# A change to a kernel

A Trainium2 kernel in raw Bass. Each change is traced through the code before it is run; then its result is given, and at the end why.

## The inputs

The reference program's inputs, by name, type and shape:

~~~text
x: float32 [32, 32, 128]
itok_B_0_63: int32 [32]
itok_B_0_2: int32 [32]
itok_B_0_7: int32 [32]
L0_cond_W: float32 [64, 128, 128]
L0_cond_b: float32 [64, 128]
L1_cond_W1: float32 [128, 32]
L1_cond_b1: float32 [32]
L1_cond_v: float32 [32]
L2_cond_weight: float32 [8, 128, 128]
L2_cond_bias: float32 [8, 128]
L3_cond_wi: float32 [512, 128]
L3_cond_wo: float32 [128, 512]
L3_cond_common_wi_a: float32 [16, 128]
L3_cond_common_wi_b: float32 [512, 16]
L3_cond_common_wo_a: float32 [16, 512]
L3_cond_common_wo_b: float32 [128, 16]
L3_cond_experts_wi_a: float32 [8, 16, 128]
L3_cond_experts_wi_b: float32 [8, 512, 16]
L3_cond_experts_wo_a: float32 [8, 16, 512]
L3_cond_experts_wo_b: float32 [8, 128, 16]
~~~

## The kernel

This version passes the check below.

~~~python
from contextlib import ExitStack
import concourse.bass as bass
from concourse import mybir
F32 = mybir.dt.float32
F32R = mybir.dt.float32r
I32 = mybir.dt.int32
BF16 = mybir.dt.bfloat16
ALU = mybir.AluOpType
ACT = mybir.ActivationFunctionType
AX_X = mybir.AxisListType.X
P = 128
ALPHA = 2.0
NEG_INF = -1e30
CONSTS = (("ident", P), ("quad", P), ("dist", 32), ("own", 32), ("krow", 1), ("prow", 1))
def build_program(nc, x, ids, consts, W0, bias, w1, W2_t, wi_side, wo_side, common, out):
    B, S, D = x.shape
    NCAT = W0.shape[0]
    A = w1.shape[1] - 2
    E = W2_t.shape[1]
    R = common.shape[0]
    F = common.shape[1] // 2 - D
    Q = P // S
    NT = B // Q
    NG = NT // 2
    GB = 2 * Q
    HT = NT // 2
    HB = B // 2
    HN = HT * P
    NC = F // P
    assert D == P and S == 32 and A == 32 and E * R == P and HN == 512 and NT == 8 and NC == 4
    KB = NCAT + E
    CAT, TYPE, EXPERT = (slice(n * B, n * B + B) for n in range(3))
    PG = 3
    SG = GB - PG
    with ExitStack() as ctx:
        def sb(name, shape, dt=F32):
            return ctx.enter_context(nc.sbuf_tensor(name, shape, dt))
        def sem(name):
            return ctx.enter_context(nc.semaphore(name))
        bank = [ctx.enter_context(nc.psum_tensor(f"bank{i}", [P, 512], F32)) for i in range(8)]
        MIX = [bank[2], bank[3], bank[7], bank[2]]
        MIX2 = [bank[2], bank[3], bank[3], bank[2]]
        TURN1 = [bank[0], bank[1], bank[5], bank[1]]
        TURN = [bank[0], bank[1], bank[0], bank[1]]
        LOW2, OUT = bank[3], bank[4]
        RING = [bank[5], bank[6], bank[7]]
        consts_sb = sb("consts_sb", [P, sum(n for _, n in CONSTS)])
        cols, at = {}, 0
        for name, n in CONSTS:
            cols[name] = consts_sb[:, at:at + n]
            at += n
        ident = cols["ident"]
        quad = cols["quad"].rearrange("p (q s) -> p q s", q=Q)
        dist, own = cols["dist"], cols["own"]
        krow, prow = cols["krow"], cols["prow"]
        ids_sb = sb("ids_sb", [P, 3 * B], I32)
        ids_f = sb("ids_f", [P, 3 * B])
        oh_idf = sb("oh_idf", [KB, B])
        onehot = sb("onehot", [KB, NT, Q, S])
        ty_own = sb("ty_own", [P, NT, Q])
        ty = sb("ty", [P, NT])
        is_ty = sb("is_ty", [P, 3, NT])
        hide_sign = sb("hide_sign", [P, NT])
        hide_side = sb("hide_side", [P, NT, S])
        hide_own = sb("hide_own", [P, NT, S])
        hidden = sb("hidden", [P, NT, S])
        n_hidden = sb("n_hidden", [P, NT])
        cnt = sb("cnt", [P, NT])
        ex_off = sb("ex_off", [P, B])
        ex_le = sb("ex_le", [P, B])
        ex_mask = sb("ex_mask", [P, B])
        warm = sb("warm", [1, 1])
        busy = sb("busy", [P, 512], BF16)
        bias_rows = sb("bias_rows", [KB, 2 * D])
        w0_sb = sb("w0_sb", [P, B, D])
        w1_sb = sb("w1_sb", [P, A + 2])
        v_blocks = sb("v_blocks", [P, Q, S])
        w2_t = sb("w2_t", [P, E, D])
        w2_sel = sb("w2_sel", [P, B, D])
        wi_side_sb = sb("wi_side_sb", [P, 2 * F + 2 * P])
        wo_side_sb = sb("wo_side_sb", [P, 2 * F])
        common_sb = sb("common_sb", [R, 2 * F + 2 * D])
        cwi_a, cwi_b = common_sb[:, 0:D], common_sb[:, D:D + F]
        cwo_a, cwo_b = common_sb[:, D + F:D + 2 * F], common_sb[:, D + 2 * F:]
        wi_sum = sb("wi_sum", [P, F])
        wo_sum = sb("wo_sum", [P, F])
        wide = {"wi": wi_sum[:, :], "ewi_b": wi_side_sb[:, F:2 * F], "small": wi_side_sb[:, 2 * F:],
                "wo": wo_sum[:, :], "ewo_a": wo_side_sb[:, F:2 * F]}
        split = {w: (sb(w + "_hi", [P, a.shape[1]], F32R), sb(w + "_lo", [P, a.shape[1]], F32R))
                 for w, a in wide.items()}
        x0 = sb("x0", [P, NT, D])
        x0_t = sb("x0_t", [P, NT, P])
        x1 = sb("x1", [P, NT, D + 2])
        x1_t = sb("x1_t", [P, NT, P])
        attn = sb("attn", [P, NT, S])
        scores = sb("scores", [P, NT, S])
        top = sb("top", [P, NT])
        below = sb("below", [P, NT, S])
        below_t = sb("below_t", [P, NT, S])
        probs_t = sb("probs_t", [P, NT, S])
        probs_b = sb("probs_b", [P, NT, Q, S])
        den = sb("den", [P, NT])
        rden = sb("rden", [P, NT])
        x2 = sb("x2", [P, NT, D])
        x2_t = sb("x2_t", [P, NT, P])
        x3 = sb("x3", [P, NT, D])
        x3_hi = sb("x3_hi", [P, NT * P], F32R)
        x3_lo = sb("x3_lo", [P, NT * P], F32R)
        low = [[sb(f"low{k}{h}", [P, HN]) for h in range(2)] for k in range(2)]
        low_hi = [[sb(f"low{k}_hi{h}", [P, HN], F32R) for h in range(2)] for k in range(2)]
        low_lo = [[sb(f"low{k}_lo{h}", [P, HN], F32R) for h in range(2)] for k in range(2)]
        hid_hi = [sb(f"hid_hi{c}", [P, HN], F32R) for c in range(NC)]
        hid_lo = [sb(f"hid_lo{c}", [P, HN], F32R) for c in range(NC)]
        mlp_t = [sb(f"mlp_t{h}", [P, HN]) for h in range(2)]
        out_sb = sb("out_sb", [P, NT, D])
        x_in = [sem(f"x_in{h}") for h in range(2)]
        w0_in = [sem(f"w0_in{g}") for g in range(NG)]
        w0_in_pool = [sem(f"w0_in_pool{g}") for g in range(NG)]
        ids_in, consts_in, w1_in, w2_in, bias_in, wi_in, wo_in, common_in = (sem(n) for n in (
            "ids_in", "consts_in", "w1_in", "w2_in", "bias_in", "wi_in", "wo_in", "common_in"))
        out_done = sem("out_done")
        w2_sel_pool = sem("w2_sel_pool")
        x0_turned, x1_turned, x2_turned, x3_turned = (sem(f"x{k}_turned") for k in range(4))
        wi_common, wo_common = sem("wi_common"), sem("wo_common")
        l0_done, attn_in, scores_done, pooled, l2_done = (sem(n) for n in (
            "l0_done", "attn_in", "scores_done", "pooled", "l2_done"))
        low_done, hid_done, low2_done, mlp_done, mlp_turned = (sem(n) for n in (
            "low_done", "hid_done", "low2_done", "mlp_done", "mlp_turned"))
        x0_t_ready, x1_t_ready, x2_t_ready, x3_hi_ready = (sem(n) for n in (
            "x0_t_ready", "x1_t_ready", "x2_t_ready", "x3_hi_ready"))
        warm_done, w2_sel_act, x0_t_ready_act, attn_ready, exp_ready = (sem(n) for n in (
            "warm_done", "w2_sel_act", "x0_t_ready_act", "attn_ready", "exp_ready"))
        hi_ready = {w: sem(w + "_hi_ready") for w in wide}
        low_hi_ready, hid_hi_ready, low2_hi_ready, mlp_copied = (sem(n) for n in (
            "low_hi_ready", "hid_hi_ready", "low2_hi_ready", "mlp_copied"))
        idf_ready, onehot_ready, ex_step, ex_ready, ty_step, mask_step, ones_ready = (
            sem(n) for n in ("idf_ready", "onehot_ready", "ex_step", "ex_ready", "ty_step", "mask_step",
                             "ones_ready"))
        mask_ready, cnt_step, cnt_ready, v_ready, wi_summed, wo_summed = (sem(n) for n in (
            "mask_ready", "cnt_step", "cnt_ready", "v_ready", "wi_summed", "wo_summed"))
        lo_ready = {w: sem(w + "_lo_ready") for w in wide}
        busy_ready, x1_ready, masked, top_ready, below_ready, below_t_ready = (sem(n) for n in (
            "busy_ready", "x1_ready", "masked", "top_ready", "below_ready", "below_t_ready"))
        probs_ready, den_ready, rden_ready, x2_ready, x3_ready, x3_lo_ready = (sem(n) for n in (
            "probs_ready", "den_ready", "rden_ready", "x2_ready", "x3_ready", "x3_lo_ready"))
        hid_used = sem("hid_used")
        low_m, low_lo_ready, hid_lo_ready, low2_m, low2_lo_ready, out_ready = (sem(n) for n in (
            "low_m", "low_lo_ready", "hid_lo_ready", "low2_m", "low2_lo_ready", "out_ready"))
        def tiles(g):
            return slice(2 * g, 2 * g + 2)
        def group_bank(b, w=P):
            return b[:, 0:2 * w].rearrange("p (t n) -> p t n", t=2)
        x_tok = x.rearrange("b s d -> (b s) d").rearrange("(t p) d -> p t d", p=P)
        out_tok = out.rearrange("b s d -> (b s) d").rearrange("(t p) d -> p t d", p=P)
        def gather_w0(eng, regs, b_first, landed):
            for k, reg in enumerate(regs):
                cat = eng.snap(reg, min_val=0, max_val=NCAT - 1)
                eng.dma_start(w0_sb[:, b_first + k, :], W0[bass.ds(cat, 1), :, :].rearrange("o d h -> (o d) h"))\
                   .then_inc(landed, 16)
        block = ctx.enter_context(nc.Block())
        @block.sync
        def _(sp):
            regs = [[sp.alloc_register(f"sp_cat{g}_{k}") for k in range(SG)] for g in range(2)]
            sp.load(regs[0], ids[0:1, 0:SG])
            gather_w0(sp, regs[0], 0, w0_in[0])
            sp.dma_start(w1_sb[:, :], w1).then_inc(w1_in, 16)
            for g in range(1, NG):
                sp.wait_ge(ids_in, 16)
                sp.load(regs[g % 2], ids_sb[0:1, GB * g:GB * g + SG])
                gather_w0(sp, regs[g % 2], GB * g, w0_in[g])
                if g == 1:
                    sp.dma_start(common_sb[:, :], common).then_inc(common_in, 16)
                    sp.dma_start(w2_t[:, :, :], W2_t).then_inc(w2_in, 16)
                    sp.dma_start(x0[:, HT:NT, :], x_tok[:, HT:NT, :]).then_inc(x_in[1], 16)
                    sp.dma_start(wi_side_sb[:, :], wi_side).then_inc(wi_in, 16)
            sp.dma_start(wo_side_sb[:, :], wo_side).then_inc(wo_in, 16)
            for h in range(2):
                for k in range(2):
                    g = 2 * h + k
                    sp.wait_ge(out_ready, g + 1)
                    sp.dma_start(out_tok[:, tiles(g), :], out_sb[:, tiles(g), :]).then_inc(out_done, 16)
            sp.wait_ge(out_done, 16 * NG)
        @block.gpsimd
        def _(pool):
            regs = [[pool.alloc_register(f"pool_cat{g}_{k}") for k in range(PG)] for g in range(2)]
            pool.load(regs[0], ids[0:1, SG:GB])
            gather_w0(pool, regs[0], SG, w0_in_pool[0])
            pool.wait_ge(ids_in, 16)
            for g in range(1, NG):
                pool.load(regs[g % 2], ids_sb[0:1, GB * g + SG:GB * g + GB])
                gather_w0(pool, regs[g % 2], GB * g + SG, w0_in_pool[g])
            ex_regs = [[pool.alloc_register(f"pool_ex{g}_{k}") for k in range(GB)] for g in range(2)]
            def select_w2(g):
                pool.load(ex_regs[g % 2], ids_sb[0:1, 2 * B + GB * g:2 * B + GB * g + GB])
                for k, reg in enumerate(ex_regs[g % 2], GB * g):
                    e = pool.snap(reg, min_val=0, max_val=E - 1)
                    pool.tensor_copy(w2_sel[:, k, :], w2_t[:, bass.ds(e, 1), :].rearrange("p o n -> p (o n)"))\
                        .then_inc(w2_sel_pool, 1)
            def weight_low(w):
                pool.wait_ge(hi_ready[w], 1)
                pool.tensor_tensor(split[w][1][:, :], wide[w], split[w][0][:, :].bitcast(F32), ALU.subtract)\
                    .then_inc(lo_ready[w], 1)
            pool.wait_ge(w2_in, 16)
            select_w2(1)
            weight_low("wi")
            weight_low("ewi_b")
            select_w2(2)
            weight_low("ewo_a")
            select_w2(3)
            weight_low("wo")
        @block.tensor
        def _(pe):
            def turn_x(src, g, b, done):
                for k in range(2):
                    mm = pe.transpose(b[:, k * P:k * P + P], src[:, 2 * g + k, 0:D], ident)
                mm.then_inc(done, 1)
            def keep_busy(n, b):
                for _ in range(n):
                    pe.matmul(b[:, :], busy[:, 0:P], busy[:, :], start=True, stop=True, skip_group_check=True)
            def turn_x0(h):
                pe.wait_ge(x_in[h], 16)
                for k in range(HT):
                    mm = pe.transpose(bank[5][:, k * P:k * P + P], x0[:, HT * h + k, :], ident)
                mm.then_inc(x0_turned, 1)
            def add_bias(g, b, k):
                for t in range(2):
                    pe.matmul(b[:, t * D:t * D + D], onehot[:, 2 * g + t, :, :].rearrange("k q s -> k (q s)"),
                              bias_rows[:, k * D:k * D + D], start=t == 0, stop=False, skip_group_check=True)
            def rows_times(src_t, w, b, g, done):
                for k in range(2):
                    for q in range(Q):
                        t = 2 * g + k
                        mm = pe.matmul(b[q * S:q * S + S, k * D:k * D + D], src_t[:, t, q * S:q * S + S],
                                       w[:, Q * t + q, :], start=False, stop=True, skip_group_check=True)
                mm.then_inc(done, 1)
            def layer0(g):
                pe.wait_ge(w0_in[g], 16 * SG)
                pe.wait_ge(w0_in_pool[g], 16 * PG)
                pe.wait_ge((x0_t_ready, x0_t_ready_act)[g // 2], 1)
                rows_times(x0_t, w0_sb, MIX[g], g, l0_done)
            def turn_x1(g):
                pe.wait_ge(x1_ready, g + 1)
                turn_x(x1, g, TURN1[g], x1_turned)
            def attn_product(g):
                pe.wait_ge(x1_t_ready, g + 1)
                for q in range(Q):
                    mm = pe.matmul(MIX[g][q * S:q * S + S, 0:2 * S].rearrange("p (t l) -> p t l", t=2),
                                   w1_sb[:, 0:A], x1_t[:, tiles(g), q * S:q * S + S], start=True, stop=True)
                mm.then_inc(attn_in, 1)
            def score_product(g):
                pe.wait_ge(attn_ready, g + 1)
                for q in range(Q):
                    mm = pe.matmul(MIX[g][q * S:q * S + S, 0:2 * S].rearrange("p (t l) -> p t l", t=2),
                                   v_blocks[:, q, :], attn[:, tiles(g), :], start=True, stop=True)
                mm.then_inc(scores_done, 1)
            def pool_rows(g):
                pe.wait_ge(probs_ready, g + 1)
                pe.wait_ge(ones_ready, 1)
                for k in range(2):
                    mm = pe.matmul(MIX[g][:, 256 * k:256 * k + D + 1],
                                   probs_b[:, 2 * g + k, :, :].rearrange("p q j -> p (q j)"),
                                   x1[:, 2 * g + k, 0:D + 1], start=True, stop=True)
                mm.then_inc(pooled, 1)
            def turn_x2(g):
                pe.wait_ge(x2_ready, 2 * (g + 1))
                turn_x(x2, g, TURN[g], x2_turned)
            def layer2(g):
                pe.wait_ge(x2_t_ready, g + 1)
                if g == 0:
                    pe.wait_ge(w2_sel_act, GB)
                else:
                    pe.wait_ge(w2_sel_pool, GB * g)
                rows_times(x2_t, w2_sel, MIX2[g], g, l2_done)
            def turn_x3(g):
                pe.wait_ge(x3_ready, g + 1)
                turn_x(x3, g, TURN[g], x3_turned)
            def three(acc, w, col, hi, lo, first, last):
                w_hi, w_lo = split[w]
                c = slice(col * P, col * P + P)
                pe.matmul(acc, w_hi[:, c], hi, start=first, stop=False, skip_group_check=True)
                pe.matmul(acc, w_hi[:, c], lo, start=False, stop=False, skip_group_check=True)
                return pe.matmul(acc, w_lo[:, c], hi, start=False, stop=last, skip_group_check=True)
            def ring(h, k):
                return RING[(5 * h + k) % 3][:, :]
            def half(a, h):
                return a[:, HN * h:HN * h + HN]
            def wait_ring(h, k):
                n = 5 * h + k - 3
                if n in (0, 5):
                    pe.wait_ge(low_m, n // 5 + 1)
                elif n > 0:
                    pe.wait_ge(hid_lo_ready, n - n // 5)
            def low_rank(h):
                wait_ring(h, 0)
                pe.wait_ge(x3_hi_ready, 2 * (h + 1))
                pe.wait_ge(x3_lo_ready, 2 * (h + 1))
                three(ring(h, 0), "small", 0, half(x3_hi, h), half(x3_lo, h), True, True).then_inc(low_done, 1)
            def hidden_dense(h, c):
                wait_ring(h, c + 1)
                three(ring(h, c + 1), "wi", c, half(x3_hi, h), half(x3_lo, h), True, False)
            def hidden_low(h, c):
                if c == 0:
                    pe.wait_ge(low_hi_ready, h + 1)
                    pe.wait_ge(low_lo_ready, h + 1)
                three(ring(h, c + 1), "ewi_b", c, low_hi[0][h][:, :], low_lo[0][h][:, :], False, True)\
                    .then_inc(hid_done, 1)
            def out_low(h, c):
                pe.wait_ge(hid_hi_ready, 4 * h + c + 1)
                pe.wait_ge(hid_lo_ready, 4 * h + c + 1)
                if c == 0 and h == 1:
                    pe.wait_ge(low2_m, 1)
                mm = three(LOW2[:, :], "ewo_a", c, hid_hi[c][:, :], hid_lo[c][:, :], c == 0, c == NC - 1)
                if c == NC - 1:
                    mm.then_inc(low2_done, 1)
            def out_dense(h, c):
                if c == 0 and h == 1:
                    pe.wait_ge(mlp_copied, 2)
                mm = three(OUT[:, :], "wo", c, hid_hi[c][:, :], hid_lo[c][:, :], c == 0, False)
                mm.then_inc(hid_used, 1)
            def out_expert(h):
                pe.wait_ge(low2_hi_ready, 1 + 2 * h)
                pe.wait_ge(low2_lo_ready, 1 + 2 * h)
                three(OUT[:, :], "small", 1, low_hi[1][h][:, :], low_lo[1][h][:, :], False, True)\
                    .then_inc(mlp_done, 1)
            def turn_mlp(h):
                pe.wait_ge(x3_lo_ready, NG)
                for g in (2 * h, 2 * h + 1):
                    pe.wait_ge(mlp_copied, g + 1)
                    if h == 1:
                        pe.wait_ge(out_ready, g - 1)
                    for k in range(2):
                        t = 2 * (g % 2) + k
                        mm = pe.transpose(TURN[g][:, k * P:k * P + P], mlp_t[h][:, t * P:t * P + P], ident)
                    mm.then_inc(mlp_turned, 1)
            def common_wi(c):
                mm = pe.matmul(bank[6][:, c * P:c * P + P], cwi_a, cwi_b[:, c * P:c * P + P], start=True, stop=True)
                if c == NC - 1:
                    mm.then_inc(wi_common, 1)
            def common_wo(c):
                mm = pe.matmul(bank[4][:, c * P:c * P + P], cwo_a[:, c * P:c * P + P], cwo_b, start=True, stop=True)
                if c == NC - 1:
                    mm.then_inc(wo_common, 1)
            pe.wait_ge(busy_ready, 1)
            keep_busy(8, bank[0])
            pe.wait_ge(consts_in, 16)
            turn_x0(0)
            pe.wait_ge(onehot_ready, 1)
            pe.wait_ge(bias_in, 16)
            add_bias(0, MIX[0], 0)
            add_bias(1, MIX[1], 0)
            keep_busy(3, bank[0])
            layer0(0)
            keep_busy(2, bank[1])
            turn_x1(0)
            keep_busy(1, bank[1])
            pe.wait_ge(w1_in, 16)
            attn_product(0)
            layer0(1)
            score_product(0)
            keep_busy(1, bank[0])
            turn_x1(1)
            pe.wait_ge(common_in, 16)
            for c in range(NC):
                common_wi(c)
            attn_product(1)
            pool_rows(0)
            score_product(1)
            pe.wait_ge(onehot_ready, 2)
            add_bias(2, MIX[2], 0)
            turn_x0(1)
            turn_x2(0)
            add_bias(0, MIX2[0], 1)
            layer2(0)
            pool_rows(1)
            common_wo(0)
            common_wo(1)
            turn_x3(0)
            common_wo(2)
            common_wo(3)
            layer0(2)
            turn_x2(1)
            add_bias(1, MIX2[1], 1)
            pe.wait_ge(x3_ready, 1)
            add_bias(3, MIX[3], 0)
            layer2(1)
            turn_x1(2)
            layer0(3)
            turn_x3(1)
            attn_product(2)
            keep_busy(1, bank[6])
            score_product(2)
            pe.wait_ge(x3_ready, 2)
            add_bias(2, MIX2[2], 1)
            pe.wait_ge(hi_ready["small"], 1)
            pe.wait_ge(lo_ready["small"], 1)
            low_rank(0)
            pe.wait_ge(hi_ready["wi"], 1)
            pe.wait_ge(lo_ready["wi"], 1)
            hidden_dense(0, 0)
            pool_rows(2)
            pe.wait_ge(x3_lo_ready, 2)
            turn_x1(3)
            attn_product(3)
            turn_x2(2)
            hidden_dense(0, 1)
            score_product(3)
            layer2(2)
            hidden_dense(0, 2)
            pe.wait_ge(hi_ready["ewi_b"], 1)
            pe.wait_ge(lo_ready["ewi_b"], 1)
            hidden_low(0, 0)
            turn_x3(2)
            hidden_low(0, 1)
            hidden_low(0, 2)
            pe.wait_ge(hi_ready["ewo_a"], 1)
            pe.wait_ge(lo_ready["ewo_a"], 1)
            out_low(0, 0)
            hidden_dense(0, 3)
            hidden_low(0, 3)
            out_low(0, 1)
            pool_rows(3)
            out_low(0, 2)
            pe.wait_ge(hi_ready["wo"], 1)
            pe.wait_ge(lo_ready["wo"], 1)
            out_dense(0, 0)
            turn_x2(3)
            out_low(0, 3)
            add_bias(3, MIX2[3], 1)
            layer2(3)
            out_dense(0, 1)
            turn_x3(3)
            out_dense(0, 2)
            out_dense(0, 3)
            low_rank(1)
            out_expert(0)
            for c in range(3):
                hidden_dense(1, c)
            for c in range(3):
                hidden_low(1, c)
            turn_mlp(0)
            out_low(1, 0)
            hidden_dense(1, 3)
            hidden_low(1, 3)
            out_low(1, 1)
            out_low(1, 2)
            out_dense(1, 0)
            out_low(1, 3)
            for c in range(1, NC):
                out_dense(1, c)
            out_expert(1)
            turn_mlp(1)
        @block.scalar
        def _(act):
            regs = [act.alloc_register(f"act_ex{k}") for k in range(GB)]
            def copy_turned(dst, b, g, col, turned, ready):
                act.wait_ge(turned, g + 1)
                act.copy(dst[:, tiles(g), :].rearrange("p t n -> p (t n)"), b[:, col:col + 2 * P]).then_inc(ready, 1)
            def select_w2(g):
                for k in range(GB):
                    e = act.snap(regs[GB * g + k], min_val=0, max_val=E - 1)
                    act.copy(w2_sel[:, GB * g + k, :], w2_t[:, bass.ds(e, 1), :].rearrange("p o n -> p (o n)"))\
                       .then_inc(w2_sel_act, 1)
            def copy_x0():
                act.wait_ge(x0_turned, 2)
                act.copy(x0_t[:, HT:NT, :].rearrange("p t n -> p (t n)"), bank[5][:, :]).then_inc(x0_t_ready_act, 1)
            def attn_tanh(g):
                act.wait_ge(attn_in, g + 1)
                act.activation(attn[:, tiles(g), :].rearrange("p t l -> p (t l)"), MIX[g][:, 0:2 * S], ACT.Tanh,
                               bias=w1_sb[:, A:A + 1]).then_inc(attn_ready, 1)
            def exp_scores(g):
                act.wait_ge(below_t_ready, g + 1)
                act.activation(probs_t[:, tiles(g), :].rearrange("p t l -> p (t l)"),
                               below_t[:, tiles(g), :].rearrange("p t l -> p (t l)"), ACT.Exp).then_inc(exp_ready, 1)
            def x3_high(g):
                act.wait_ge(x3_turned, g + 1)
                act.copy(x3_hi[:, 2 * P * g:2 * P * (g + 1)], TURN[g][:, 0:2 * P]).then_inc(x3_hi_ready, 1)
            def weight_high(w):
                act.copy(split[w][0][:, :], wide[w]).then_inc(hi_ready[w], 1)
            def low_high(k, h, m, ready, parts=1):
                for i in range(parts):
                    act.wait_ge(m, h + 1 + i)
                    c = slice(i * HN // parts, (i + 1) * HN // parts)
                    act.copy(low_hi[k][h][:, c], low[k][h][:, c]).then_inc(ready, 1)
            def hidden_high(h, c):
                act.wait_ge(hid_done, 4 * h + c + 1)
                if h == 1:
                    act.wait_ge(hid_used, c + 1)
                act.activation(hid_hi[c][:, :], RING[(5 * h + c + 1) % 3][:, :], ACT.Relu).then_inc(hid_hi_ready, 1)
            def copy_mlp(h):
                act.wait_ge(mlp_done, h + 1)
                for k in range(2):
                    c = slice(2 * P * k, 2 * P * (k + 1))
                    act.copy(mlp_t[h][:, c], OUT[:, c]).then_inc(mlp_copied, 1)
            act.dma_start(ids_sb[:, :], ids.partition_broadcast(P)).then_inc(ids_in, 16)
            act.dma_start(consts_sb[:, :], consts).then_inc(consts_in, 16)
            act.dma_start(x0[:, 0:HT, :], x_tok[:, 0:HT, :]).then_inc(x_in[0], 16)
            act.dma_start(bias_rows[:, :], bias).then_inc(bias_in, 16)
            act.wait_ge(ones_ready, 1)
            act.activation(warm[:, :], x1[0:1, 0, D:D + 1], ACT.Exp).then_inc(warm_done, 1)
            act.wait_ge(ids_in, 16)
            act.load(regs, ids_sb[0:1, 2 * B:2 * B + GB])
            copy_turned(x1_t, TURN1[0], 0, 0, x1_turned, x1_t_ready)
            attn_tanh(0)
            copy_turned(x1_t, TURN1[1], 1, 0, x1_turned, x1_t_ready)
            exp_scores(0)
            attn_tanh(1)
            act.wait_ge(w2_in, 16)
            select_w2(0)
            copy_turned(x2_t, TURN[0], 0, 0, x2_turned, x2_t_ready)
            exp_scores(1)
            copy_x0()
            act.wait_ge(wi_in, 16)
            weight_high("small")
            act.wait_ge(wi_summed, 1)
            weight_high("wi")
            x3_high(0)
            copy_turned(x2_t, TURN[1], 1, 0, x2_turned, x2_t_ready)
            weight_high("ewi_b")
            copy_turned(x1_t, TURN1[2], 2, 0, x1_turned, x1_t_ready)
            x3_high(1)
            attn_tanh(2)
            exp_scores(2)
            act.wait_ge(wo_in, 16)
            weight_high("ewo_a")
            copy_turned(x1_t, TURN1[3], 3, 0, x1_turned, x1_t_ready)
            attn_tanh(3)
            act.wait_ge(wo_summed, 1)
            weight_high("wo")
            copy_turned(x2_t, TURN[2], 2, 0, x2_turned, x2_t_ready)
            low_high(0, 0, low_m, low_hi_ready)
            hidden_high(0, 0)
            x3_high(2)
            hidden_high(0, 1)
            exp_scores(3)
            hidden_high(0, 2)
            hidden_high(0, 3)
            copy_turned(x2_t, TURN[3], 3, 0, x2_turned, x2_t_ready)
            x3_high(3)
            low_high(1, 0, low2_m, low2_hi_ready)
            low_high(0, 1, low_m, low_hi_ready)
            copy_mlp(0)
            for c in range(NC):
                hidden_high(1, c)
            low_high(1, 1, low2_m, low2_hi_ready, parts=2)
            copy_mlp(1)
        @block.vector
        def _(dve):
            def copy_x0():
                dve.wait_ge(x0_turned, 1)
                dve.tensor_copy(x0_t[:, 0:HT, :].rearrange("p t n -> p (t n)"), bank[5][:, :]).then_inc(x0_t_ready, 1)
            def make_x1(g):
                dve.wait_ge(l0_done, g + 1)
                dve.wait_ge(x_in[g // 2], 16)
                dve.tensor_tensor(x1[:, tiles(g), 0:D], group_bank(MIX[g]), x0[:, tiles(g), :], ALU.add)\
                   .then_inc(x1_ready, 1)
            def below_top(g):
                t = tiles(g)
                dve.wait_ge(scores_done, g + 1)
                dve.scalar_tensor_tensor(out=scores[:, t, :], in0=hidden[:, t, :], scalar=NEG_INF,
                                         in1=group_bank(MIX[g], S), op0=ALU.mult, op1=ALU.add).then_inc(masked, 1)
                dve.wait_ge(masked, g + 1)
                dve.tensor_reduce(top[:, t], scores[:, t, :], AX_X, ALU.max).then_inc(top_ready, 1)
                dve.wait_ge(top_ready, g + 1)
                dve.tensor_tensor(below[:, t, :], scores[:, t, :], top[:, t].unsqueeze(2).to_broadcast([P, 2, S]),
                                  ALU.subtract).then_inc(below_ready, 1)
                dve.wait_ge(below_ready, g + 1)
                dve.transpose(below_t[:, t, :].rearrange("p t l -> p (t l)"),
                              below[:, t, :].rearrange("p t l -> p (t l)")).then_inc(below_t_ready, 1)
            def block_probs(g):
                dve.wait_ge(exp_ready, g + 1)
                for k in range(2):
                    ins = dve.tensor_tensor(probs_b[:, 2 * g + k, :, :],
                                            probs_t[:, 2 * g + k, :].unsqueeze(1).to_broadcast([P, Q, S]),
                                            quad[:, :, :], ALU.mult)
                ins.then_inc(probs_ready, 1)
            def make_x2(g):
                t = tiles(g)
                dve.wait_ge(pooled, g + 1)
                dve.tensor_tensor(den[:, t], MIX[g][:, :].rearrange("p (t n) -> p t n", t=2)[:, :, D],
                                  cnt[:, t], ALU.mult).then_inc(den_ready, 1)
                dve.wait_ge(den_ready, g + 1)
                dve.reciprocal(rden[:, t], den[:, t]).then_inc(rden_ready, 1)
                dve.wait_ge(rden_ready, g + 1)
                for k in range(2):
                    dve.scalar_tensor_tensor(out=x2[:, 2 * g + k, :], in0=MIX[g][:, 256 * k:256 * k + D],
                                             scalar=rden[:, 2 * g + k:2 * g + k + 1], in1=x1[:, 2 * g + k, 0:D],
                                             op0=ALU.mult, op1=ALU.add).then_inc(x2_ready, 1)
            def make_x3(g):
                dve.wait_ge(l2_done, g + 1)
                dve.tensor_tensor(x3[:, tiles(g), :], group_bank(MIX2[g]), x2[:, tiles(g), :], ALU.add)\
                   .then_inc(x3_ready, 1)
            def x3_low(g):
                c = slice(2 * P * g, 2 * P * (g + 1))
                dve.wait_ge(x3_hi_ready, g + 1)
                dve.tensor_tensor(x3_lo[:, c], TURN[g][:, 0:2 * P], x3_hi[:, c].bitcast(F32), ALU.subtract)\
                   .then_inc(x3_lo_ready, 1)
            def add_common(w_sum, w_t, b, done, ready):
                dve.wait_ge(done, 1)
                dve.scalar_tensor_tensor(out=w_sum[:, :], in0=b[:, :], scalar=ALPHA, in1=w_t[:, 0:F],
                                         op0=ALU.mult, op1=ALU.add).then_inc(ready, 1)
            def weight_low(w):
                dve.wait_ge(hi_ready[w], 1)
                dve.tensor_tensor(split[w][1][:, :], wide[w], split[w][0][:, :].bitcast(F32), ALU.subtract)\
                   .then_inc(lo_ready[w], 1)
            def mask_low(k, h, b, done, m, parts=1):
                dve.wait_ge(done, h + 1)
                n = HB // parts
                for i in range(parts):
                    c = slice(i * n * S, (i + 1) * n * S)
                    dve.tensor_tensor(low[k][h][:, c].rearrange("p (b s) -> p b s", s=S),
                                      b[:, c].rearrange("p (b s) -> p b s", s=S),
                                      ex_mask[:, HB * h + i * n:HB * h + i * n + n].unsqueeze(2).to_broadcast([P, n, S]),
                                      ALU.mult).then_inc(m, 1)
            def low_low(k, h, hi_ready, ready, parts=1):
                for i in range(parts):
                    dve.wait_ge(hi_ready, h + 1 + i)
                    c = slice(i * HN // parts, (i + 1) * HN // parts)
                    dve.tensor_tensor(low_lo[k][h][:, c], low[k][h][:, c], low_hi[k][h][:, c].bitcast(F32),
                                      ALU.subtract).then_inc(ready, 1)
            def hidden_lo(h, c):
                dve.wait_ge(hid_hi_ready, 4 * h + c + 1)
                dve.scalar_tensor_tensor(out=hid_lo[c][:, :], in0=RING[(5 * h + c + 1) % 3][:, :], scalar=0.0,
                                         in1=hid_hi[c][:, :].bitcast(F32), op0=ALU.max, op1=ALU.subtract)\
                   .then_inc(hid_lo_ready, 1)
            def finish(h):
                for g in (2 * h, 2 * h + 1):
                    dve.wait_ge(mlp_turned, g + 1)
                    dve.tensor_tensor(out_sb[:, tiles(g), :], group_bank(TURN[g]), x3[:, tiles(g), :],
                                      ALU.add).then_inc(out_ready, 1)
            dve.memset(busy[:, :], 0.0).then_inc(busy_ready, 1)
            dve.memset(x1[:, :, D:D + 2], 1.0).then_inc(ones_ready, 1)
            dve.wait_ge(ids_in, 16)
            dve.tensor_copy(oh_idf[0:NCAT, :], ids_sb[0:NCAT, CAT]).then_inc(idf_ready, 1)
            dve.tensor_copy(oh_idf[NCAT:KB, :], ids_sb[NCAT:KB, EXPERT]).then_inc(idf_ready, 1)
            dve.tensor_copy(ids_f[:, :], ids_sb[:, :]).then_inc(idf_ready, 1)
            dve.wait_ge(consts_in, 16)
            dve.wait_ge(idf_ready, 2)
            for h in range(2):
                dve.tensor_scalar(onehot[:, HT * h:HT * h + HT, :, :].rearrange("p t q s -> p (t q) s"),
                                  oh_idf[:, HB * h:HB * h + HB].unsqueeze(2).to_broadcast([KB, HB, S]),
                                  krow[0:KB, :], None, ALU.is_equal).then_inc(onehot_ready, 1)
            dve.wait_ge(idf_ready, 3)
            dve.tensor_tensor(ty_own[:, :, :], ids_f[:, TYPE].rearrange("p (t q) -> p t q", q=Q),
                              quad[:, :, 0].unsqueeze(1).to_broadcast([P, NT, Q]), ALU.mult).then_inc(ty_step, 1)
            copy_x0()
            dve.wait_ge(ty_step, 1)
            dve.tensor_reduce(ty[:, :], ty_own[:, :, :], AX_X, ALU.add).then_inc(ty_step, 1)
            dve.wait_ge(ty_step, 2)
            for n, op in enumerate((ALU.is_equal, ALU.is_equal, ALU.is_ge)):
                dve.tensor_scalar(is_ty[:, n, :], ty[:, :], float(n), None, op).then_inc(ty_step, 1)
            dve.wait_ge(w1_in, 16)
            dve.tensor_scalar(v_blocks[:, :, :], quad, w1_sb[:, A + 1:A + 2], None, ALU.mult).then_inc(v_ready, 1)
            dve.wait_ge(ty_step, 5)
            dve.tensor_tensor(hide_sign[:, :], is_ty[:, 0, :], is_ty[:, 1, :], ALU.subtract).then_inc(mask_step, 1)
            dve.wait_ge(mask_step, 1)
            dve.tensor_tensor(hide_side[:, :, :], hide_sign[:, :].unsqueeze(2).to_broadcast([P, NT, S]),
                              dist.unsqueeze(1).to_broadcast([P, NT, S]), ALU.mult).then_inc(mask_step, 1)
            dve.tensor_tensor(hide_own[:, :, :], is_ty[:, 2, :].unsqueeze(2).to_broadcast([P, NT, S]),
                              own.unsqueeze(1).to_broadcast([P, NT, S]), ALU.mult).then_inc(mask_step, 1)
            dve.wait_ge(mask_step, 3)
            dve.scalar_tensor_tensor(out=hidden[:, :, :], in0=hide_side[:, :, :], scalar=0.0, in1=hide_own[:, :, :],
                                     op0=ALU.is_gt, op1=ALU.add).then_inc(mask_ready, 1)
            make_x1(0)
            dve.wait_ge(mask_ready, 1)
            dve.tensor_reduce(n_hidden[:, :], hidden[:, :, :], AX_X, ALU.add).then_inc(cnt_step, 1)
            dve.wait_ge(cnt_step, 1)
            dve.tensor_scalar(cnt[:, :], n_hidden[:, :], -1.0, float(S), ALU.mult, ALU.add).then_inc(cnt_ready, 1)
            make_x1(1)
            below_top(0)
            block_probs(0)
            below_top(1)
            dve.wait_ge(cnt_ready, 1)
            make_x2(0)
            block_probs(1)
            dve.wait_ge(wi_in, 16)
            add_common(wi_sum, wi_side_sb, bank[6], wi_common, wi_summed)
            make_x3(0)
            make_x2(1)
            x3_low(0)
            weight_low("small")
            make_x1(2)
            make_x3(1)
            make_x1(3)
            x3_low(1)
            dve.tensor_scalar(ex_off[:, :], ids_f[:, EXPERT], float(R), prow, ALU.mult, ALU.subtract).then_inc(ex_step, 1)
            dve.wait_ge(ex_step, 1)
            dve.tensor_scalar(ex_le[:, :], ex_off[:, :], 0.0, ALPHA, ALU.is_le, ALU.mult).then_inc(ex_step, 1)
            below_top(2)
            dve.wait_ge(ex_step, 2)
            dve.scalar_tensor_tensor(out=ex_mask[:, :], in0=ex_off[:, :], scalar=float(1 - R), in1=ex_le[:, :],
                                     op0=ALU.is_ge, op1=ALU.mult).then_inc(ex_ready, 1)
            block_probs(2)
            dve.wait_ge(ex_ready, 1)
            mask_low(0, 0, RING[0], low_done, low_m)
            make_x2(2)
            dve.wait_ge(wo_in, 16)
            add_common(wo_sum, wo_side_sb, bank[4], wo_common, wo_summed)
            low_low(0, 0, low_hi_ready, low_lo_ready)
            below_top(3)
            make_x3(2)
            hidden_lo(0, 0)
            hidden_lo(0, 1)
            x3_low(2)
            hidden_lo(0, 2)
            block_probs(3)
            make_x2(3)
            hidden_lo(0, 3)
            make_x3(3)
            mask_low(1, 0, LOW2, low2_done, low2_m)
            x3_low(3)
            low_low(1, 0, low2_hi_ready, low2_lo_ready)
            mask_low(0, 1, RING[2], low_done, low_m)
            low_low(0, 1, low_hi_ready, low_lo_ready)
            for c in range(3):
                hidden_lo(1, c)
            finish(0)
            hidden_lo(1, 3)
            mask_low(1, 1, LOW2, low2_done, low2_m, parts=2)
            low_low(1, 1, low2_hi_ready, low2_lo_ready, parts=2)
            finish(1)
def kernel(x, itok_B_0_63, itok_B_0_2, itok_B_0_7, L0_cond_W, L0_cond_b, L1_cond_W1, L1_cond_b1, L1_cond_v,
           L2_cond_weight, L2_cond_bias, L3_cond_wi, L3_cond_wo, L3_cond_common_wi_a, L3_cond_common_wi_b,
           L3_cond_common_wo_a, L3_cond_common_wo_b, L3_cond_experts_wi_a, L3_cond_experts_wi_b,
           L3_cond_experts_wo_a, L3_cond_experts_wo_b):
    import numpy as _np
    import concourse.bacc as _bacc
    from concourse import mybir as _mybir
    from concourse.bass_utils import run_bass_kernel_spmd as _run
    S = x.shape[1]
    ncat, D = L0_cond_b.shape
    E = L2_cond_bias.shape[0]
    F = L3_cond_wi.shape[0]
    p = _np.arange(P)[:, None]
    l = _np.arange(S)[None, :]
    j = p % S
    parts = {"ident": _np.eye(P), "quad": p // S == _np.arange(P)[None, :] // S, "dist": l - j, "own": l == j,
             "krow": _np.where(p < ncat, p, p - ncat), "prow": p}
    consts = _np.concatenate([parts[name] for name, _ in CONSTS], axis=1).astype(_np.float32)
    bias = _np.zeros((ncat + E, 2 * D), L0_cond_b.dtype)
    bias[:ncat, :D] = L0_cond_b
    bias[ncat:, D:] = L2_cond_bias
    def by_chunk(w):
        return _np.asarray(w).reshape(F // P, P, -1).transpose(1, 0, 2).reshape(P, -1)
    def expert_t(w):
        return _np.asarray(w).transpose(0, 2, 1).reshape(P, -1)
    spread = lambda w: _np.tile(_np.asarray(w), P // S)[:, None]
    arrays = {
        "x": x,
        "ids": _np.concatenate([itok_B_0_63, itok_B_0_2, itok_B_0_7])[None, :],
        "consts": consts,
        "W0": L0_cond_W,
        "bias": bias,
        "w1": _np.concatenate([L1_cond_W1, spread(L1_cond_b1), spread(L1_cond_v)], axis=1),
        "W2_t": _np.asarray(L2_cond_weight).transpose(2, 0, 1),
        "wi_side": _np.concatenate([_np.asarray(L3_cond_wi).T, expert_t(L3_cond_experts_wi_b),
                                    _np.asarray(L3_cond_experts_wi_a).reshape(P, D).T,
                                    expert_t(L3_cond_experts_wo_b)], axis=1),
        "wo_side": _np.concatenate([by_chunk(_np.asarray(L3_cond_wo).T),
                                    by_chunk(_np.asarray(L3_cond_experts_wo_a).reshape(P, F).T)], axis=1),
        "common": _np.concatenate([L3_cond_common_wi_a, _np.asarray(L3_cond_common_wi_b).T,
                                   L3_cond_common_wo_a, _np.asarray(L3_cond_common_wo_b).T], axis=1),
    }
    arrays = {name: _np.ascontiguousarray(a) for name, a in arrays.items()}
    nc = _bacc.Bacc("TRN2", target_bir_lowering=False, num_devices=1)
    dram = {name: nc.dram_tensor(name + "_dram", a.shape, _mybir.dt.from_np(a.dtype), kind="ExternalInput").ap()
            for name, a in arrays.items()}
    out = nc.dram_tensor("out_dram", tuple(x.shape), _mybir.dt.from_np(_np.dtype("float32")), kind="ExternalOutput").ap()
    build_program(nc, out=out, **dram)
    r = _run(nc, [{name + "_dram": a for name, a in arrays.items()}], core_ids=[0])
    return r.results[0]["out_dram"]
~~~

## The check

Each version is built for the chip and then run in the instruction-level simulator with its race detector on. The run must end, and the outputs must be finite and agree with the reference within bounds. A version can fail by a data race, a semaphore race, a deadlock, NaN or inf, wrong values, a read of memory that it has not written, or a refusal by the build. The simulator fills memory that was never written with NaN and refuses most reads of bytes that still belong to an earlier tile.

## Change 1, to the kernel above

~~~diff
--- before.py
+++ after.py
@@ -38,9 +38,10 @@
         def sem(name):
             return ctx.enter_context(nc.semaphore(name))
         bank = [ctx.enter_context(nc.psum_tensor(f"bank{i}", [P, 512], F32)) for i in range(8)]
-        MIX = [bank[2], bank[3], bank[7], bank[2]]
+        MIX0 = [bank[2], bank[3], bank[7], bank[2]]
+        MIX = [bank[2], bank[3], bank[3], bank[2]]
         MIX2 = [bank[2], bank[3], bank[3], bank[2]]
-        TURN1 = [bank[0], bank[1], bank[5], bank[1]]
+        TURN1 = [bank[0], bank[1], bank[6], bank[1]]
         TURN = [bank[0], bank[1], bank[0], bank[1]]
         LOW2, OUT = bank[3], bank[4]
         RING = [bank[5], bank[6], bank[7]]
@@ -237,7 +238,7 @@
                 pe.wait_ge(w0_in[g], 16 * SG)
                 pe.wait_ge(w0_in_pool[g], 16 * PG)
                 pe.wait_ge((x0_t_ready, x0_t_ready_act)[g // 2], 1)
-                rows_times(x0_t, w0_sb, MIX[g], g, l0_done)
+                rows_times(x0_t, w0_sb, MIX0[g], g, l0_done)
             def turn_x1(g):
                 pe.wait_ge(x1_ready, g + 1)
                 turn_x(x1, g, TURN1[g], x1_turned)
@@ -249,6 +250,7 @@
                 mm.then_inc(attn_in, 1)
             def score_product(g):
                 pe.wait_ge(attn_ready, g + 1)
+                pe.wait_ge(v_ready, 1)
                 for q in range(Q):
                     mm = pe.matmul(MIX[g][q * S:q * S + S, 0:2 * S].rearrange("p (t l) -> p t l", t=2),
                                    v_blocks[:, q, :], attn[:, tiles(g), :], start=True, stop=True)
@@ -346,8 +348,8 @@
             turn_x0(0)
             pe.wait_ge(onehot_ready, 1)
             pe.wait_ge(bias_in, 16)
-            add_bias(0, MIX[0], 0)
-            add_bias(1, MIX[1], 0)
+            add_bias(0, MIX0[0], 0)
+            add_bias(1, MIX0[1], 0)
             keep_busy(3, bank[0])
             layer0(0)
             keep_busy(2, bank[1])
@@ -355,82 +357,87 @@
             keep_busy(1, bank[1])
             pe.wait_ge(w1_in, 16)
             attn_product(0)
+            keep_busy(2, bank[1])
             layer0(1)
             score_product(0)
             keep_busy(1, bank[0])
             turn_x1(1)
             pe.wait_ge(common_in, 16)
-            for c in range(NC):
-                common_wi(c)
+            common_wi(0)
+            common_wi(1)
             attn_product(1)
+            keep_busy(2, bank[0])
             pool_rows(0)
             score_product(1)
+            common_wi(2)
+            common_wi(3)
             pe.wait_ge(onehot_ready, 2)
-            add_bias(2, MIX[2], 0)
+            add_bias(2, MIX0[2], 0)
             turn_x0(1)
+            common_wo(0)
+            common_wo(1)
+            keep_busy(2, bank[0])
+            pool_rows(1)
             turn_x2(0)
             add_bias(0, MIX2[0], 1)
             layer2(0)
-            pool_rows(1)
-            common_wo(0)
-            common_wo(1)
+            turn_x2(1)
+            add_bias(1, MIX2[1], 1)
             turn_x3(0)
+            layer2(1)
+            layer0(2)
+            turn_x3(1)
+            pe.wait_ge(x3_ready, 1)
+            add_bias(3, MIX0[3], 0)
+            turn_x1(2)
+            layer0(3)
             common_wo(2)
             common_wo(3)
-            layer0(2)
-            turn_x2(1)
-            add_bias(1, MIX2[1], 1)
-            pe.wait_ge(x3_ready, 1)
-            add_bias(3, MIX[3], 0)
-            layer2(1)
-            turn_x1(2)
-            layer0(3)
-            turn_x3(1)
-            attn_product(2)
-            keep_busy(1, bank[6])
-            score_product(2)
-            pe.wait_ge(x3_ready, 2)
-            add_bias(2, MIX2[2], 1)
             pe.wait_ge(hi_ready["small"], 1)
             pe.wait_ge(lo_ready["small"], 1)
             low_rank(0)
+            pe.wait_ge(x3_ready, 2)
+            attn_product(2)
             pe.wait_ge(hi_ready["wi"], 1)
             pe.wait_ge(lo_ready["wi"], 1)
             hidden_dense(0, 0)
-            pool_rows(2)
+            score_product(2)
+            pe.wait_ge(x1_ready, 3)
+            hidden_dense(0, 1)
             pe.wait_ge(x3_lo_ready, 2)
             turn_x1(3)
+            hidden_dense(0, 2)
             attn_product(3)
-            turn_x2(2)
-            hidden_dense(0, 1)
-            score_product(3)
-            layer2(2)
-            hidden_dense(0, 2)
             pe.wait_ge(hi_ready["ewi_b"], 1)
             pe.wait_ge(lo_ready["ewi_b"], 1)
             hidden_low(0, 0)
+            pool_rows(2)
+            hidden_low(0, 1)
+            score_product(3)
+            hidden_low(0, 2)
+            turn_x2(2)
+            hidden_dense(0, 3)
+            add_bias(2, MIX2[2], 1)
+            layer2(2)
+            hidden_low(0, 3)
             turn_x3(2)
-            hidden_low(0, 1)
-            hidden_low(0, 2)
+            pe.wait_ge(x3_ready, 3)
             pe.wait_ge(hi_ready["ewo_a"], 1)
             pe.wait_ge(lo_ready["ewo_a"], 1)
             out_low(0, 0)
-            hidden_dense(0, 3)
-            hidden_low(0, 3)
+            pool_rows(3)
             out_low(0, 1)
-            pool_rows(3)
             out_low(0, 2)
-            pe.wait_ge(hi_ready["wo"], 1)
-            pe.wait_ge(lo_ready["wo"], 1)
-            out_dense(0, 0)
             turn_x2(3)
             out_low(0, 3)
             add_bias(3, MIX2[3], 1)
             layer2(3)
-            out_dense(0, 1)
+            pe.wait_ge(hi_ready["wo"], 1)
+            pe.wait_ge(lo_ready["wo"], 1)
+            out_dense(0, 0)
             turn_x3(3)
-            out_dense(0, 2)
-            out_dense(0, 3)
+            for c in range(1, NC):
+                out_dense(0, c)
             low_rank(1)
             out_expert(0)
             for c in range(3):
@@ -506,33 +513,33 @@
             attn_tanh(1)
             act.wait_ge(w2_in, 16)
             select_w2(0)
-            copy_turned(x2_t, TURN[0], 0, 0, x2_turned, x2_t_ready)
             exp_scores(1)
             copy_x0()
+            copy_turned(x2_t, TURN[0], 0, 0, x2_turned, x2_t_ready)
             act.wait_ge(wi_in, 16)
             weight_high("small")
             act.wait_ge(wi_summed, 1)
             weight_high("wi")
-            x3_high(0)
             copy_turned(x2_t, TURN[1], 1, 0, x2_turned, x2_t_ready)
             weight_high("ewi_b")
+            x3_high(0)
+            x3_high(1)
             copy_turned(x1_t, TURN1[2], 2, 0, x1_turned, x1_t_ready)
-            x3_high(1)
-            attn_tanh(2)
-            exp_scores(2)
             act.wait_ge(wo_in, 16)
             weight_high("ewo_a")
+            attn_tanh(2)
+            low_high(0, 0, low_m, low_hi_ready)
             copy_turned(x1_t, TURN1[3], 3, 0, x1_turned, x1_t_ready)
-            attn_tanh(3)
+            exp_scores(2)
             act.wait_ge(wo_summed, 1)
             weight_high("wo")
+            attn_tanh(3)
+            hidden_high(0, 0)
+            hidden_high(0, 1)
             copy_turned(x2_t, TURN[2], 2, 0, x2_turned, x2_t_ready)
-            low_high(0, 0, low_m, low_hi_ready)
-            hidden_high(0, 0)
-            x3_high(2)
-            hidden_high(0, 1)
             exp_scores(3)
             hidden_high(0, 2)
+            x3_high(2)
             hidden_high(0, 3)
             copy_turned(x2_t, TURN[3], 3, 0, x2_turned, x2_t_ready)
             x3_high(3)
@@ -551,7 +558,7 @@
             def make_x1(g):
                 dve.wait_ge(l0_done, g + 1)
                 dve.wait_ge(x_in[g // 2], 16)
-                dve.tensor_tensor(x1[:, tiles(g), 0:D], group_bank(MIX[g]), x0[:, tiles(g), :], ALU.add)\
+                dve.tensor_tensor(x1[:, tiles(g), 0:D], group_bank(MIX0[g]), x0[:, tiles(g), :], ALU.add)\
                    .then_inc(x1_ready, 1)
             def below_top(g):
                 t = tiles(g)
@@ -573,13 +580,14 @@
                                             probs_t[:, 2 * g + k, :].unsqueeze(1).to_broadcast([P, Q, S]),
                                             quad[:, :, :], ALU.mult)
                 ins.then_inc(probs_ready, 1)
-            def make_x2(g):
+            def make_den(g):
                 t = tiles(g)
                 dve.wait_ge(pooled, g + 1)
                 dve.tensor_tensor(den[:, t], MIX[g][:, :].rearrange("p (t n) -> p t n", t=2)[:, :, D],
                                   cnt[:, t], ALU.mult).then_inc(den_ready, 1)
                 dve.wait_ge(den_ready, g + 1)
                 dve.reciprocal(rden[:, t], den[:, t]).then_inc(rden_ready, 1)
+            def make_x2(g):
                 dve.wait_ge(rden_ready, g + 1)
                 for k in range(2):
                     dve.scalar_tensor_tensor(out=x2[:, 2 * g + k, :], in0=MIX[g][:, 256 * k:256 * k + D],
@@ -648,8 +656,6 @@
             dve.wait_ge(ty_step, 2)
             for n, op in enumerate((ALU.is_equal, ALU.is_equal, ALU.is_ge)):
                 dve.tensor_scalar(is_ty[:, n, :], ty[:, :], float(n), None, op).then_inc(ty_step, 1)
-            dve.wait_ge(w1_in, 16)
-            dve.tensor_scalar(v_blocks[:, :, :], quad, w1_sb[:, A + 1:A + 2], None, ALU.mult).then_inc(v_ready, 1)
             dve.wait_ge(ty_step, 5)
             dve.tensor_tensor(hide_sign[:, :], is_ty[:, 0, :], is_ty[:, 1, :], ALU.subtract).then_inc(mask_step, 1)
             dve.wait_ge(mask_step, 1)
@@ -661,6 +667,8 @@
             dve.scalar_tensor_tensor(out=hidden[:, :, :], in0=hide_side[:, :, :], scalar=0.0, in1=hide_own[:, :, :],
                                      op0=ALU.is_gt, op1=ALU.add).then_inc(mask_ready, 1)
             make_x1(0)
+            dve.wait_ge(w1_in, 16)
+            dve.tensor_scalar(v_blocks[:, :, :], quad, w1_sb[:, A + 1:A + 2], None, ALU.mult).then_inc(v_ready, 1)
             dve.wait_ge(mask_ready, 1)
             dve.tensor_reduce(n_hidden[:, :], hidden[:, :, :], AX_X, ALU.add).then_inc(cnt_step, 1)
             dve.wait_ge(cnt_step, 1)
@@ -670,39 +678,43 @@
             block_probs(0)
             below_top(1)
             dve.wait_ge(cnt_ready, 1)
+            make_den(0)
+            block_probs(1)
             make_x2(0)
-            block_probs(1)
             dve.wait_ge(wi_in, 16)
             add_common(wi_sum, wi_side_sb, bank[6], wi_common, wi_summed)
+            make_den(1)
+            make_x2(1)
             make_x3(0)
-            make_x2(1)
+            weight_low("small")
+            dve.tensor_scalar(ex_off[:, :], ids_f[:, EXPERT], float(R), prow, ALU.mult, ALU.subtract).then_inc(ex_step, 1)
             x3_low(0)
-            weight_low("small")
-            make_x1(2)
-            make_x3(1)
-            make_x1(3)
-            x3_low(1)
-            dve.tensor_scalar(ex_off[:, :], ids_f[:, EXPERT], float(R), prow, ALU.mult, ALU.subtract).then_inc(ex_step, 1)
             dve.wait_ge(ex_step, 1)
             dve.tensor_scalar(ex_le[:, :], ex_off[:, :], 0.0, ALPHA, ALU.is_le, ALU.mult).then_inc(ex_step, 1)
-            below_top(2)
+            make_x3(1)
+            make_x1(2)
+            x3_low(1)
             dve.wait_ge(ex_step, 2)
             dve.scalar_tensor_tensor(out=ex_mask[:, :], in0=ex_off[:, :], scalar=float(1 - R), in1=ex_le[:, :],
                                      op0=ALU.is_ge, op1=ALU.mult).then_inc(ex_ready, 1)
-            block_probs(2)
+            make_x1(3)
             dve.wait_ge(ex_ready, 1)
             mask_low(0, 0, RING[0], low_done, low_m)
-            make_x2(2)
+            below_top(2)
+            low_low(0, 0, low_hi_ready, low_lo_ready)
+            block_probs(2)
             dve.wait_ge(wo_in, 16)
             add_common(wo_sum, wo_side_sb, bank[4], wo_common, wo_summed)
-            low_low(0, 0, low_hi_ready, low_lo_ready)
+            make_den(2)
+            make_x2(2)
+            hidden_lo(0, 0)
             below_top(3)
+            hidden_lo(0, 1)
+            block_probs(3)
+            hidden_lo(0, 2)
             make_x3(2)
-            hidden_lo(0, 0)
-            hidden_lo(0, 1)
             x3_low(2)
-            hidden_lo(0, 2)
-            block_probs(3)
+            make_den(3)
             make_x2(3)
             hidden_lo(0, 3)
             make_x3(3)
~~~

### Trace

1. Hunks in order.
- Bank tables: MIX0 keeps [2,3,7,2]; MIX becomes [2,3,3,2]; TURN1[2] goes from bank 5 to bank 6.
- layer0, the layer-0 add_bias calls and make_x1 use MIX0.
- score_product gains a wait on v_ready.
- The PE program is reordered from attn_product(0) to out_dense(0, c), with keep_busy on banks 0 and 1 added and the bank 6 one dropped.
- ACT: the x2_t copies, x3_high, low_high(0,0), attn_tanh, exp_scores and hidden_high are reordered.
- DVE: make_x2 is split into make_den and make_x2, v_blocks moves after make_x1(0), and the tail is reordered.

2. v_blocks. Its write now follows make_x1(0), and still has "dve.wait_ge(w1_in, 16)". Can score_product read it early? "pe.wait_ge(v_ready, 1)" closes that; v_ready has a single increment. make_x1(0) needs only l0_done 1, which PE reaches before score_product(0), so no cycle arises.

3. Added keep_busy calls. Two write bank 1 after attn_product(0): bank 1 has no reader until turn_x1(1). Those on bank 0 follow attn_product(0), whose x1_t_ready 1 means ACT has finished reading bank 0. turn_x2(0) then overwrites bank 0 with transposes in the same PE order. Nothing is exposed.

4. Banks 2 and 3, groups 0 and 1. make_x1(1) reads bank 3; attn_product(1) follows x1_t_ready 2, which stems from x1_ready 2. pool_rows(g) waits probs_ready g+1, behind below_top(g)'s read. add_bias(0) rewrites bank 2 after turn_x2(0)'s "x2_ready, 2 * (g + 1)" = 2, so both halves of make_x2(0) have read. add_bias(1) on bank 3 follows turn_x2(1), x2_ready 4. The wider gap between make_den(0) and make_x2(0) holds only block_probs(1), and PE writes nothing to bank 2 in it.

5. Bank 3 for group 2. Its previous content is layer2(1), read by make_x3(1). "pe.wait_ge(x3_ready, 2)" stands just before attn_product(2). attn_tanh(2) gives attn_ready 3 before score_product(2); pool_rows(2) waits probs_ready 3; add_bias(2, MIX2[2]) on the same bank follows turn_x2(2) with x2_ready 6; out_low(0,0) on LOW2 = bank 3 follows "pe.wait_ge(x3_ready, 3)". The whole chain is ordered.

6. Bank 2 for group 3. add_bias(3, MIX0[3]) comes after x3_ready 1, past make_x3(0). layer0(3) adds to it; between them only bank 6 is written, so the has_written bits stay set. attn_product(3) needs x1_t_ready 4, past make_x1(3). pool_rows(3) needs probs_ready 4; add_bias(3, MIX2[3]) follows x2_ready 8.

7. Bank 6: turn_x1(2) versus add_common's read of common_wi. PE never waits wi_summed directly. Does anything order it? turn_x1(2) waits x1_ready 3, the increment of make_x1(2), which stands behind add_common on DVE. The Trainium skill calls VectorE's queue strict FIFO and says the next op does not start until the pipe empties, so completion of make_x1(2) implies that read has ended. Next writer: hidden_dense(0,0), RING[1], after attn_product(2)'s x1_t_ready 3, the increment of ACT's copy from bank 6. Good.

8. Banks 5 and 7. low_rank(0) writes RING[0] = bank 5; ACT's copy_x0 of it ended by x0_t_ready_act, waited in layer0(2). hidden_dense(0,1) writes RING[(0+2)%3] = bank 7; make_x1(2) read it, and "pe.wait_ge(x1_ready, 3)" precedes. hidden_dense(0,2) uses bank 5 again with n = 0, waiting low_m 1. hidden_dense(0,3): n = 1, hid_lo_ready 1, and hidden_lo(0,0) reads bank 6, the bank reused. low_rank(1): n = 2, hid_lo_ready 2, bank 7. All agree.

9. Banks 0 and 1 late. turn_x3(0) on bank 0 follows layer2(0)'s x2_t_ready 1. turn_x3(1) on bank 1 follows layer2(1)'s x2_t_ready 2. turn_x1(3) on bank 1 and turn_x2(2) on bank 0 follow x3_lo_ready 2, past both reads of x3_high and x3_low. turn_x3(2) follows x2_t_ready 3. turn_x2(3) on bank 1 follows x1_t_ready 4 from attn_product(3); turn_x3(3) follows x2_t_ready 4. Bank 4: common_wo ends before out_dense(0,0), whose hi_ready["wo"] stems from wo_summed.

10. Deadlock, first half. ACT after exp_scores(1) waits x0_turned 2; turn_x0(1) stands before pool_rows(1), so it is reached. DVE: make_den(0) needs pooled 1, PE's pool_rows(0), which needs only block_probs(0). block_probs(1) needs exp 2, behind select_w2(0) on ACT. add_common needs wi_common, issued before pool_rows(1). ACT waits wi_summed, then copies x2_t(1) for layer2(1). x3_low(0) on DVE waits x3_high(0), which ACT issues after ewi_b; its turn_x3(0) precedes layer2(1). make_x3(1), then make_x1(2), then x3_low(1): turn_x3(1) needs only x3_ready 2 and ACT's x3_high(1) is next. No cycle.

11. Deadlock, middle. mask_low(0,0) needs low_rank(0), which needs x3_lo_ready 2: earlier on DVE. ACT attn_tanh(2) precedes low_high(0,0); DVE mask_low precedes below_top(2). x1_t(3) follows low_high(0,0), while PE's turn_x1(3) waits only x1_ready 4. exp_scores(2) precedes "wo_summed, 1", and DVE block_probs(2) precedes add_common(wo), so that pair runs forward. attn_tanh(3) has attn_in 4 from attn_product(3). hidden_lo(0,0) needs hidden_high(0,0) and hidden_low(0,0), issued before pool_rows(2). below_top(3) needs score_product(3), after hidden_low(0,1), which has no later dependence.

12. Deadlock, end. turn_x2(2) needs make_x2(2), before hidden_lo(0,0) on DVE. hidden_dense(0,3) needs hidden_lo(0,0). ACT x2_t(2) precedes exp_scores(3). make_x3(2) follows hidden_lo(0,2), whose hidden_low(0,2) is already issued. x3_low(2) needs x3_high(2), ahead of hidden_high(0,3); turn_x3(2) precedes out_low(0,0). make_den(3) needs pool_rows(3), after out_low(0,0), hid counts 1. out_low(0,2) needs hid 3, met before make_x3(2). turn_x2(3) comes before out_low(0,3), and make_x2(3) before hidden_lo(0,3). Pool's order (select 1, wi, ewi_b, select 2, ewo_a, select 3, wo) matches layer2's 8, 16, 24 and the weight waits.

13. Counted semaphores: the order 0,1,2,3 is kept for x1_t, x2_t, x3_hi, attn, exp, pooled, l0, l2 and hid, each with one incrementing engine. ex_step: ex_off, x3_low(0), wait 1, ex_le, wait 2, mask; unchanged meaning. rden is waited before use as a pointer scalar.

14. Accumulation flags: each add_bias group, the ring groups and LOW2's four out_low calls meet no other start=True in their own bank while open; pool_rows(3) between out_low calls writes bank 2. No operand shape or dtype changes.

15. Weighing: no fault found. The riskiest new access is turn_x1(2) into bank 6, closed by x1_ready 3 behind add_common on DVE's FIFO, followed by MIX[2] on bank 3, closed by the x3_ready 2 wait. The forecast is a pass.

Verdict before the run: it passes the check (chance of passing: 90 in 100).

### Result

The version passed the check.

## Why change 1 passed

A near version failed with a data race:

~~~text
RaceCondition: Single-core race (core 0)
READ(v_blocks) without proper synchronization with prior op WRITE(v_blocks) which is DVE instruction #19, but this READ is only synchronized with DVE instructions through #18.
Prior Instruction I-1150 : DVE TensorScalarPtr wait:S[w1_in]>=16 out=[dt.float32@v_blocks_set:[[128, 128], [1, 128]]] in=[dt.float32@consts_sb_set+128:[[322, 128], [1, 128]], dt.float32@w1_sb_set+33:[[34, 128], [1, 1]]] op0=AluOpType.mult reverse0=False op1=AluOpType.bypass reverse1=False apply_transpose=False is_tensor_scalar_addr=False is_scalar_tensor_tensor=False is_tensor_tensor_scan=False negate_second_output=False  update:S[v_ready]++1
[cut]
~~~

From that version to this one (the hunks that bear on the fault; 10 others are left out):

~~~diff
--- before.py
+++ after.py
@@ -250,4 +251,5 @@
             def score_product(g):
                 pe.wait_ge(attn_ready, g + 1)
+                pe.wait_ge(v_ready, 1)
                 for q in range(Q):
                     mm = pe.matmul(MIX[g][q * S:q * S + S, 0:2 * S].rearrange("p (t l) -> p t l", t=2),
~~~

The easiest place to break was `score_product(0)`, which reads `v_blocks` on PE. In the kernel before the change, `v_blocks` was written before `make_x1(0)`. `x1_ready` 1 came from a later DVE instruction, so the chain `x1_ready`, `x1_t_ready`, `attn_in`, `attn_ready` covered the write.

The change puts the write after `make_x1(0)`. Counting DVE instructions from the first memset, `make_x1(0)` is #18 and the `v_blocks` write is #19. The near version's message says the read "is only synchronized with DVE instructions through #18", the instruction whose increment starts that chain. The message cuts off the reader; it is likely `score_product(0)`, the first matmul on `v_blocks`. Its DVE write already increments `v_ready`, but nothing waited on it. The line that differs is `pe.wait_ge(v_ready, 1)`. `v_ready` has one increment, so value 1 means the write is complete.

The deciding rule comes from the code and the message: a wait covers only instructions up to the one that incremented. The architecture page adds that engines run in parallel and meet only through semaphores. The wait makes no cycle: the write needs `w1_in` and the `make_x1(0)` ahead of it, which rests on `layer0(0)`, issued earlier on PE.

On a chip. No chip run of this version is shown, and a pass in the simulator leaves that open.

The trace in hindsight. Step 2 decided it: it asked about the early read and closed it with the `v_ready` wait.

Two steps overstate. Step 2, "make_x1(0) needs only l0_done 1": it also waits `x_in[0]` at 16. Step 10, "pool_rows(0), which needs only block_probs(0)": it also waits `ones_ready` 1. Neither adds a cycle, since both come from work issued earlier.

Step 7's order for bank 6 stands, but step 7 quotes the drain rule without the limit that the Trainium skill's VectorE page sets on it, that a next op which is not held starts earlier. The order also has a second chain in the code: ACT waits `wi_summed` 1 before copying `x2_t` for group 1, and `layer2(1)` waits for that copy before `turn_x1(2)`.

The pass settles, in the simulator, the doubts about banks 2, 3 and 6 and the deadlock steps. No step rested on left-out lines. Step 15 ranked bank 6 above the `v_blocks` move.

To carry over. When a write moves past the instruction whose increment used to cover it, count again which producer instruction each reader's wait chain reaches, and look for a wait on the moved write's own semaphore.
